# Pairwise bilinear embedding interactions followed by a three-layer top network

A Trainium2 kernel in raw Bass, and a series of changes to it. Each change is traced through the code, then its result is given.

The kernel handles 2048 rows in four blocks of 512. In each block Pool gathers rows of 32 tables into four `rows` slots, PE transposes them, and the scalar and vector engines split them into float32r high and low parts; PE multiplies these by pair weights for 256 duos, the vector engine multiplies by `xT`, and PE sums into `z_ps`. The weights are split once, during block 0: SP loads quads of four duos into two `w_raw` slots, the scalar engine copies them into `w_split_a` or `w_split_b`, and the vector engine (quads 0 to 31 and 58 to 63) or Pool (32 to 57) turns the upper 64 partitions into the low part. After the blocks, PE and the scalar engine run three dense layers on the stored sums and the dense inputs. Counting semaphores order the engines; `w_ready` counts split quads.

## The inputs

The reference program's inputs, by name, type and shape:

~~~text
dense_ctx: float32 [2048, 16]
ids: int32 [2048, 32]
tbl_0: float32 [1250, 64]
tbl_1: float32 [1000, 64]
tbl_2: float32 [1250, 64]
tbl_3: float32 [12500, 64]
tbl_4: float32 [1250, 64]
tbl_5: float32 [1250, 64]
tbl_6: float32 [125000, 64]
tbl_7: float32 [125000, 64]
tbl_8: float32 [1250, 64]
tbl_9: float32 [125000, 64]
tbl_10: float32 [1250, 64]
tbl_11: float32 [1250, 64]
tbl_12: float32 [12500, 64]
tbl_13: float32 [1000, 64]
tbl_14: float32 [12500, 64]
tbl_15: float32 [1250, 64]
tbl_16: float32 [12500, 64]
tbl_17: float32 [12500, 64]
tbl_18: float32 [1000, 64]
tbl_19: float32 [12500, 64]
tbl_20: float32 [1250, 64]
tbl_21: float32 [1000, 64]
tbl_22: float32 [1250, 64]
tbl_23: float32 [12500, 64]
tbl_24: float32 [1250, 64]
tbl_25: float32 [1000, 64]
tbl_26: float32 [1250, 64]
tbl_27: float32 [1250, 64]
tbl_28: float32 [1000, 64]
tbl_29: float32 [1250, 64]
tbl_30: float32 [1000, 64]
tbl_31: float32 [1000, 64]
W_top1: float32 [512, 512]
b_top1: float32 [512]
W_top2: float32 [512, 256]
b_top2: float32 [256]
W_top3: float32 [256, 1]
L0_rec_W: float32 [496, 64, 64]
~~~

## The kernel

This version passes the check below.

~~~python
from contextlib import ExitStack
import concourse.bass as bass
import concourse.mybir as mybir
import numpy as np
F32 = mybir.dt.float32
F32R = mybir.dt.float32r
I32 = mybir.dt.int32
ALU = mybir.AluOpType
ACT = mybir.ActivationFunctionType
F, D, P = 32, 64, 128
BATCH, BLK = 2048, 512
NBLK = BATCH // BLK
TB = BLK // P
DUO = 2 * D
NPAIR = F * (F - 1) // 2
NM = F // 2
GROUPS = list(range(F - 2, -1, -1))
DUOS = [(i, m) for i in GROUPS for m in sorted(range((i + 1) // 2, NM), reverse=i == 0)]
NDUO = len(DUOS)
NUNIT = NDUO // 2
NQUAD = NDUO // 4
QCH = 16
NCH = NQUAD // QCH
NGRP = len(GROUPS)
FIRST = {i: next(d for d, (g, _) in enumerate(DUOS) if g == i) for i in GROUPS}
LAST = {i: max(d for d, (g, _) in enumerate(DUOS) if g == i) for i in GROUPS}
LAST_UNIT = {m: max(d for d, (_, k) in enumerate(DUOS) if k == m) // 2 for m in range(NM)}
NROWS = 4
NWRAW = 2
NPROD = 4
NLEFT = 3
NTWICE = 3
LAG = 4
W_AHEAD = 3
W_PART = 3 * 4 * QCH
W_POOL = (32, 58)
F_VECTOR = 22
def pair_index(i, j):
    return i * F - i * (i + 1) // 2 + (j - i - 1)
def halves(d):
    i, m = DUOS[d]
    return [pair_index(i, j) if j > i else None for j in (2 * m, 2 * m + 1)]
EMPTY = [d for d in range(NDUO) if halves(d)[0] is None]
def loads(n):
    order = sorted(range(4 * n, 4 * n + 4), key=lambda d: DUOS[d][1]) if DUOS[4 * n][0] == 0 else range(4 * n, 4 * n + 4)
    runs = []
    for c, p in enumerate(h for d in order for h in halves(d)):
        if p is None:
            continue
        if runs and runs[-1][0] + runs[-1][2] == c and runs[-1][1] + runs[-1][2] == p:
            runs[-1][2] += 1
        else:
            runs.append([c, p, 1])
    return [(c * D, p, k) for c, p, k in runs]
def pieces(n):
    if DUOS[4 * n][0] == 0:
        return [(DUO * k + D * (halves(4 * n + k)[0] is None), DUO * (3 - k) + D * (halves(4 * n + k)[0] is None),
                 DUO - D * (halves(4 * n + k)[0] is None)) for k in range(4)]
    spans = []
    for c, _, k in loads(n):
        if spans and spans[-1][0] + spans[-1][2] == c:
            spans[-1][2] += k * D
        else:
            spans.append([c, c, k * D])
    return spans
def z_row(d):
    return d // (4 * QCH), 32 * (d % 4) + 2 * (d // 4 % QCH)
def twice_slots():
    slots, place = {}, 0
    for i in GROUPS:
        slots[i] = place % NTWICE
        place += 2 if i in (8, 5) else 1
    return slots
SLOT = twice_slots()
def before_in_ring(slots, order, x):
    at = order.index(x)
    for k in range(at - 1, at - 1 - len(order), -1):
        if slots[order[k]] == slots[x]:
            return (0 if k >= 0 else -1), order[k]
def block_steps():
    before = {d: [] for d in range(NDUO)}
    at = 0
    for i in GROUPS[2:]:
        _, user = before_in_ring(SLOT, GROUPS, i)
        free = FIRST[min(i + 2, F - 2)] if user != i + 2 else FIRST[i + 1]
        if i % 2 == 1:
            at_lo = min(at + 4, FIRST[i])
            before[at_lo].append(("lo", i // 2, 0))
            free = max(free, min(at_lo + 4, FIRST[i]))
        at = max(at, free)
        before[at].append(("f", i, 0))
        if i % 2 == 0 and i > 0:
            before[at].append(("x", i // 2 - 1, 0))
    for at, kind, v in ((4, "x", NM - 1), (6, "lo", NM - 1), (8, "f", F - 2), (8, "x", NM - 2),
                        (11, "lo", NM - 2), (13, "f", F - 3)):
        before[FIRST[0] + at].append((kind, v, 1))
    steps = []
    for d in range(NDUO):
        steps += before[d] + [("left", d, 0)]
        n, rest = divmod(d - 3 - LAG, 4)
        if rest == 0:
            steps.append(("sum", n % NQUAD, 0 if n >= 0 else -1))
    return steps
PROLOGUE = [("x", NM - 1, 0), ("lo", NM - 1, 0), ("f", F - 2, 0),
            ("x", NM - 2, 0), ("lo", NM - 2, 0), ("f", F - 3, 0)]
STEPS = block_steps()
def steps_of(first, last):
    steps = [s for s in STEPS if not (first and s[2] < 0) and not (last and s[2] > 0)]
    if last:
        steps += [(kind, v, 0) for kind, v, o in STEPS if o < 0]
    return (PROLOGUE if first else []) + steps
F_UPPER = {m: max(0, min(F - 1 - F_VECTOR, F - 1 - (2 * m + 2))) for m in range(NM)}
F_COUNT = {i: F - 1 - i for i in GROUPS}
X_COUNT = {m: NM - m for m in range(NM)}
X_AT = {v: sum(k == "left" for k, _, _ in STEPS[:at]) for at, (kind, v, o) in enumerate(STEPS) if (kind, o) == ("x", 0)}
TOP_STEPS = [(1, 0), (1, 1), (2, 0), (1, 2), (2, 1), (3, 0), (1, 3), (2, 2), (3, 1), (2, 3), (3, 2), (3, 3)]
def wait(engine, semaphore, value):
    if not isinstance(value, int) or value > 0:
        engine.wait_ge(semaphore, value)
def over_blocks(engine, body):
    body(0, True, False)
    with engine.Fori(1, NBLK - 1) as b:
        body(b, False, False)
    body(NBLK - 1, False, True)
def build(nc, t):
    H1, H2 = t["W_top2"].shape
    ND = t["dense_ctx"].shape[1]
    K1, K2 = H1 // P, H2 // P
    tables = [t[f"tbl_{f}"] for f in range(F)]
    w_top1 = t["W_top1"]
    z_dram = nc.dram_tensor("z_dram", (NBLK, P, NCH, BLK), F32, kind="Internal").ap()
    w1_dram = nc.dram_tensor("w1_dram", (P, NCH, H1), F32, kind="Internal").ap()
    dense_dram = nc.dram_tensor("dense_dram", (ND, NBLK, BLK), F32, kind="Internal").ap()
    assert ND == len(EMPTY)
    with ExitStack() as ctx:
        sb = lambda name, shape, dt=F32: ctx.enter_context(nc.sbuf_tensor(name, shape, dt))
        ps = lambda name, shape: ctx.enter_context(nc.psum_tensor(name, shape, F32))
        sem = lambda name: ctx.enter_context(nc.semaphore(name))
        ident = sb("ident", [P, P])
        pick = sb("pick", [P, 64])
        w_raw = sb("w_raw", [P, NWRAW, 4 * DUO])
        xT = sb("xT", [P, NM, BLK])
        x_parts = sb("x_parts", [P, 2, BLK], F32R)
        x_twice = sb("x_twice", [P, NTWICE, 2, BLK], F32R)
        rows = sb("rows", [P, NROWS, TB, 2, D])
        prod = sb("prod", [P, NPROD, 2, BLK])
        z_out = sb("z_out", [P, BLK])
        ids_now = sb("ids_now", [P, TB, F], I32)
        with nc.sbuf_tensor("w_split_a", [P, W_PART, DUO], F32R) as w_a, \
                nc.sbuf_tensor("w_split_b", [P, NDUO - W_PART, DUO], F32R) as w_b:
            pass
        w1 = sb("w1", [P, NCH, H1])
        w2 = sb("w2", [P, K1, H2])
        w3 = sb("w3", [P, K2])
        b1 = sb("b1", [P, K1])
        b2 = sb("b2", [P, K2])
        zT = sb("zT", [P, NBLK, NCH, BLK])
        h1T = sb("h1T", [P, 2, K1, BLK])
        h2T = sb("h2T", [P, 2, K2, BLK])
        y_sb = sb("y_sb", [1, BATCH])
        N_TOP_IN = 5
        def w_cols(d, a, e):
            part, d = (w_a, d) if d < W_PART else (w_b, d - W_PART)
            return part[:, :, :].rearrange("p d c -> p (d c)")[:, DUO * d + a:DUO * d + e]
        left = ps("left", [P, 2 * NLEFT, BLK])
        z_ps = ps("z_ps", [P, BLK])
        x_ps = ps("x_ps", [P, BLK])
        h1_ps, h2_ps, y_ps = left[:, 0:2, :], left[:, 2:4, :], left[0:1, 4, :]
        dense = z_out[:, 0:BATCH // P * ND].rearrange("p (t k) -> p t k", k=ND)
        dense_ps = left[0:ND, 0:NBLK, :]
        denseT = prod[0:ND, 2:4, :, :].rearrange("k a b n -> k (a b) n")
        first_ids_loaded = sem("first_ids_loaded")
        ids_loaded = sem("ids_loaded")
        const_set = sem("const_set")
        consts = sem("consts")
        w_zeroed = sem("w_zeroed")
        rows_loaded = [sem(f"rows_loaded{r}") for r in range(NROWS)]
        w_loaded = [sem(f"w_loaded{r}") for r in range(NWRAW)]
        w_hi = sem("w_hi")
        w_ready = sem("w_ready")
        pairs_begun = sem("pairs_begun")
        x_in_psum = sem("x_in_psum")
        x_ready = sem("x_ready")
        x_hi = sem("x_hi")
        x_lo = sem("x_lo")
        f_ready = sem("f_ready")
        left_done = sem("left_done")
        prod_ready = sem("prod_ready")
        sum_done = sem("sum_done")
        z_copied = sem("z_copied")
        z_stored = sem("z_stored")
        w1_moved = sem("w1_moved")
        top_in = sem("top_in")
        zT_in = [sem(f"zT_in{b}") for b in range(NBLK)]
        dense_in = sem("dense_in")
        dense_in_psum = sem("dense_in_psum")
        denseT_ready = sem("denseT_ready")
        dense_stored = sem("dense_stored")
        dense_rows_in = [sem("dense_rows_in"), sem("last_dense_rows_in")]
        f_upper = sem("f_upper")
        h1_in_psum = sem("h1_in_psum")
        h1_ready = sem("h1_ready")
        h2_in_psum = sem("h2_in_psum")
        h2_ready = sem("h2_ready")
        y_in_psum = sem("y_in_psum")
        y_ready = sem("y_ready")
        y_out = sem("y_out")
        block = ctx.enter_context(nc.Block())
        @block.sync
        def _(sp):
            def store_z(b, c):
                sp.wait_ge(z_copied, NCH * b + c + 1)
                sp.dma_start(z_dram[b, :, c, :], z_out[:, :]).then_inc(z_stored, 16)
            sp.dma_start(ids_now[:, :, :], t["ids"].rearrange("(t p) f -> p t f", p=P)[:, 0:TB, :]).then_inc(first_ids_loaded, 16)
            sp.dma_start(dense[:, :, :], t["dense_ctx"].rearrange("(t p) k -> p t k", p=P)).then_inc(dense_in, 16)
            for n in range(NQUAD):
                if n == NWRAW:
                    sp.wait_ge(denseT_ready, 1)
                    sp.dma_start(dense_dram[:, :, :], denseT).then_inc(dense_stored, 16)
                if n >= NWRAW:
                    sp.wait_ge(w_ready, n - NWRAW + 1)
                for c, p, k in loads(n):
                    for half in (0, D):
                        sp.dma_start(w_raw[half:half + D, n % NWRAW, c:c + k * D].rearrange("d (p e) -> d p e", e=D),
                                     t["L0_rec_W"][p:p + k, :, :].rearrange("p d e -> d p e")).then_inc(w_loaded[n % NWRAW], 16)
                if n % QCH == 8 and n > QCH:
                    store_z(0, n // QCH - 1)
            store_z(0, NCH - 1)
            for c in range(NCH):
                for d in range(4 * QCH * c, 4 * QCH * (c + 1)):
                    _, r = z_row(d)
                    lower, upper = halves(d)
                    if lower is None:
                        k = NPAIR + EMPTY.index(d)
                        sp.dma_start(w1_dram[r:r + 1, c, :], w_top1[k:k + 1, :]).then_inc(w1_moved, 16)
                        sp.dma_start(w1_dram[r + 1:r + 2, c, :], w_top1[upper:upper + 1, :]).then_inc(w1_moved, 16)
                    else:
                        sp.dma_start(w1_dram[r:r + 2, c, :], w_top1[lower:lower + 2, :]).then_inc(w1_moved, 16)
                store_z(1, c)
            with sp.Fori(2, NBLK - 1) as b:
                for c in range(NCH):
                    store_z(b, c)
            for c in range(NCH - 1):
                store_z(NBLK - 1, c)
            sp.wait_ge(left_done, NDUO * (NBLK - 1) + W_PART)
            sp.wait_ge(w1_moved, 16 * (NDUO + len(EMPTY)))
            sp.wait_ge(z_stored, 16 * NCH * (NBLK - 1))
            sp.wait_ge(dense_stored, 16)
            sp.dma_start(w1[:, :, :], w1_dram[:, :, :]).then_inc(top_in, 16)
            for b in range(NBLK - 1):
                sp.dma_start(zT[:, b, :, :], z_dram[b, :, :, :]).then_inc(zT_in[b], 16)
            sp.dma_start(w2[:, :, :], t["W_top2"].rearrange("(k p) n -> p k n", p=P)).then_inc(top_in, 16)
            sp.dma_start(b1[:, :], t["b_top1"].rearrange("(k p) -> p k", p=P), allow_slow_non_contiguous=True).then_inc(top_in, 16)
            sp.dma_start(b2[:, :], t["b_top2"].rearrange("(k p) -> p k", p=P), allow_slow_non_contiguous=True).then_inc(top_in, 16)
            sp.dma_start(w3[:, :], t["W_top3"].rearrange("(k p) o -> p (k o)", p=P), allow_slow_non_contiguous=True).then_inc(top_in, 16)
            def dense_rows(b, e):
                for k, d in enumerate(EMPTY):
                    c, r = z_row(d)
                    sp.dma_start(zT[r:r + 1, b:e, c, :], dense_dram[k:k + 1, b:e, :]).then_inc(dense_rows_in[b // (NBLK - 1)], 16)
            for b in range(NBLK - 1):
                sp.wait_ge(zT_in[b], 16)
            dense_rows(0, NBLK - 1)
            store_z(NBLK - 1, NCH - 1)
            sp.wait_ge(z_stored, 16 * NCH * NBLK)
            sp.dma_start(zT[:, NBLK - 1, :, :], z_dram[NBLK - 1, :, :, :]).then_inc(zT_in[NBLK - 1], 16)
            sp.wait_ge(zT_in[NBLK - 1], 16)
            dense_rows(NBLK - 1, NBLK)
            sp.wait_ge(y_ready, NBLK)
            sp.dma_start(t["y"].rearrange("b o -> o b"), y_sb[:, :]).then_inc(y_out, 16)
            sp.wait_ge(y_out, 16)
        @block.gpsimd
        def _(pool):
            nc.gpsimd.memset(ident[:, :], 0.0).then_inc(const_set, 1)
            nc.gpsimd.memset(pick[:, :], 0.0).then_inc(const_set, 1)
            pool.wait_ge(const_set, 2)
            nc.gpsimd.affine_select(out=ident[:, :], in_=ident[:, :], compare_op=ALU.not_equal, fill=1.0,
                                    base=0, pattern=[[-1, P]], channel_multiplier=1).then_inc(consts, 1)
            pool.wait_ge(consts, 1)
            nc.gpsimd.memset(pick[0:D, 30:31], 1.0).then_inc(consts, 1)
            pool.wait_ge(consts, 2)
            nc.gpsimd.memset(pick[D:P, 31:32], 1.0).then_inc(consts, 1)
            ids = t["ids"].rearrange("(t p) f -> p t f", p=P)
            def split_w(n):
                pool.wait_ge(w_ready, n)
                pool.wait_ge(w_hi, n + 1)
                for to, at, k in pieces(n):
                    cols = w_cols(4 * n, to, to + k)[D:P, :]
                    last = nc.gpsimd.tensor_tensor(cols, w_raw[D:P, n % NWRAW, at:at + k], cols, ALU.subtract)
                last.then_inc(w_ready, 1)
            def body(b, first):
                w_next = W_POOL[0]
                if not first:
                    for r in range(NROWS):
                        pool.wait_ge(rows_loaded[r], 16 * 2 * TB * (NM // NROWS) * b)
                    pool.dma_start(ids_now[:, :, :], ids[:, bass.ds(b * TB, TB), :]).then_inc(ids_loaded, 16)
                    pool.wait_ge(ids_loaded, 16 * b)
                else:
                    pool.wait_ge(first_ids_loaded, 16)
                for s in range(NM):
                    m = NM - 1 - s
                    r = s % NROWS
                    if first and s >= NROWS:
                        w_end = min(W_POOL[1], (X_AT.get(m + NROWS, 0) - 1) // 4 + W_AHEAD)
                        if w_next < w_end:
                            for k in range(1, NROWS + 1):
                                pool.wait_ge(rows_loaded[(s - k) % NROWS], 16 * 2 * TB * ((s - k) // NROWS + 1))
                        while w_next < w_end:
                            split_w(w_next)
                            w_next += 1
                        if w_next > W_POOL[0]:
                            pool.wait_ge(w_ready, w_next)
                    wait(pool, x_in_psum, NM * b + s - NROWS + 1)
                    pool.sem_inc(pairs_begun, 1)
                    for f in (2 * m + 1, 2 * m):
                        for k in range(TB):
                            pool.indirect_dma_start(
                                rows[:, r, k, f % 2, :], None, tables[f],
                                bass.IndirectOffsetOnAxis(ap=ids_now[:, k, f:f + 1], axis=0),
                            ).then_inc(rows_loaded[r], 16)
                for r in range(NROWS if first else 0):
                    pool.wait_ge(rows_loaded[r], 16 * 2 * TB * NM // NROWS)
                while first and w_next < W_POOL[1]:
                    split_w(w_next)
                    w_next += 1
                if first:
                    pool.wait_ge(w_ready, W_POOL[1])
            body(0, True)
            with pool.Fori(1, NBLK) as b:
                body(b, False)
        @block.scalar
        def _(act):
            def split_w(n):
                count = sum(2 * len(loads(k)) for k in range(n % NWRAW, n + 1, NWRAW))
                act.wait_ge(w_loaded[n % NWRAW], 16 * count)
                for to, at, k in pieces(n):
                    last = nc.scalar.activation(w_cols(4 * n, to, to + k), w_raw[:, n % NWRAW, at:at + k], ACT.Copy)
                last.then_inc(w_hi, 1)
            def body(b0, first, final):
                w_next = 0
                for kind, v, o in steps_of(first, final):
                    b = b0 + o
                    if first and kind == "left" and v % 4 == 0:
                        while w_next < min(NQUAD, v // 4 + W_AHEAD):
                            split_w(w_next)
                            w_next += 1
                    if kind == "x":
                        wait(act, x_in_psum, NM * b + X_COUNT[v])
                        wait(act, prod_ready, NUNIT * b - NUNIT + LAST_UNIT[v] + 1)
                        nc.scalar.activation(xT[:, v, :], x_ps[:, :], ACT.Copy).then_inc(x_ready, 1)
                        wait(act, f_ready, NGRP * b + F_COUNT.get(2 * v + 2, 0))
                        wait(act, f_upper, (F - 1 - F_VECTOR) * b + F_UPPER[v])
                        nc.scalar.activation(x_parts[:, 0, :], x_ps[:, :], ACT.Copy).then_inc(x_hi, 1)
                    if kind == "f":
                        wait(act, x_lo, NM * b + X_COUNT[v // 2])
                        ob, user = before_in_ring(SLOT, GROUPS, v)
                        wait(act, left_done, NDUO * (b + ob) + LAST[user] + 1)
                        parts = x_parts[D * (v % 2):D * (v % 2) + D, :, :]
                        last = nc.scalar.activation(x_twice[0:D, SLOT[v], :, :], parts, ACT.Copy)
                        if v < F_VECTOR:
                            last = nc.scalar.activation(x_twice[D:P, SLOT[v], :, :], parts, ACT.Copy)
                        last.then_inc(f_ready, 1)
                    if kind == "sum" and v % QCH == QCH - 1:
                        c = v // QCH
                        wait(act, sum_done, NQUAD * b + v + 1)
                        wait(act, z_stored, 16 * (NCH * b + c))
                        nc.scalar.activation(z_out[:, :], z_ps[:, :], ACT.Copy).then_inc(z_copied, 1)
            act.wait_ge(dense_in_psum, 1)
            nc.scalar.activation(denseT, dense_ps, ACT.Copy).then_inc(denseT_ready, 1)
            over_blocks(act, body)
            act.wait_ge(top_in, 16 * N_TOP_IN)
            for layer, b in TOP_STEPS:
                if layer == 1:
                    for q in range(K1):
                        act.wait_ge(h1_in_psum, K1 * b + q + 1)
                        if b >= 2:
                            act.wait_ge(h2_in_psum, K2 * (b - 1))
                        nc.scalar.activation(h1T[:, b % 2, q, :], h1_ps[:, (K1 * b + q) % 2, :], ACT.Relu,
                                             bias=b1[:, q:q + 1]).then_inc(h1_ready, 1)
                if layer == 2:
                    for q in range(K2):
                        act.wait_ge(h2_in_psum, K2 * b + q + 1)
                        if b >= 2:
                            act.wait_ge(y_in_psum, b - 1)
                        nc.scalar.activation(h2T[:, b % 2, q, :], h2_ps[:, (K2 * b + q) % 2, :], ACT.Relu,
                                             bias=b2[:, q:q + 1]).then_inc(h2_ready, 1)
                if layer == 3:
                    act.wait_ge(y_in_psum, b + 1)
                    nc.scalar.activation(y_sb[:, b * BLK:(b + 1) * BLK], y_ps, ACT.Copy).then_inc(y_ready, 1)
        @block.vector
        def _(dve):
            for d in EMPTY:
                last = nc.vector.memset(w_cols(d, 0, D).bitcast(F32), 0.0)
            last.then_inc(w_zeroed, 1)
            def split_w(n):
                if n == W_POOL[1]:
                    dve.wait_ge(w_ready, n)
                dve.wait_ge(w_hi, n + 1)
                for to, at, k in pieces(n):
                    cols = w_cols(4 * n, to, to + k)[D:P, :]
                    last = nc.vector.tensor_tensor(cols, w_raw[D:P, n % NWRAW, at:at + k], cols, ALU.subtract)
                last.then_inc(w_ready, 1)
            def body(b0, first, final):
                w_next = 0
                for kind, v, o in steps_of(first, final):
                    b = b0 + o
                    if first and kind == "left" and v % 4 == 0:
                        while w_next < min(NQUAD, v // 4 + W_AHEAD):
                            if not W_POOL[0] <= w_next < W_POOL[1]:
                                split_w(w_next)
                            w_next += 1
                    if kind == "f" and v >= F_VECTOR:
                        wait(dve, x_hi, NM * b + X_COUNT[v // 2])
                        wait(dve, x_lo, NM * b + X_COUNT[v // 2])
                        ob, user = before_in_ring(SLOT, GROUPS, v)
                        wait(dve, left_done, NDUO * (b + ob) + LAST[user] + 1)
                        nc.vector.tensor_copy(x_twice[D:P, SLOT[v], :, :],
                                              x_parts[D * (v % 2):D * (v % 2) + D, :, :]).then_inc(f_upper, 1)
                    if kind == "lo":
                        wait(dve, x_hi, NM * b + X_COUNT[v])
                        wait(dve, f_upper, (F - 1 - F_VECTOR) * b + F_UPPER[v])
                        nc.vector.tensor_tensor(x_parts[:, 1, :], x_ps[:, :], x_parts[:, 0, :],
                                                ALU.subtract).then_inc(x_lo, 1)
                    if kind == "left" and v % 2 == 1:
                        u = v // 2
                        m0, m1 = DUOS[v - 1][1], DUOS[v][1]
                        wait(dve, left_done, NDUO * b + v + 1)
                        wait(dve, x_ready, NM * b + X_COUNT[min(m0, m1)])
                        if first and u == 2:
                            dve.wait_ge(dense_stored, 16)
                        wait(dve, sum_done, NQUAD * b + (u - NPROD) // 2 + 1)
                        if m0 == m1:
                            other = xT[:, m0:m0 + 1, :].to_broadcast([P, 2, BLK])
                        else:
                            step = m1 - m0
                            other = xT[:, m0:m1 + 1:step, :] if step > 0 else xT[:, m0:m1 - 1 if m1 else None:step, :]
                        nc.vector.tensor_tensor(prod[:, u % NPROD, :, :], left[:, 2 * (u % NLEFT):2 * (u % NLEFT) + 2, :],
                                                other, ALU.mult).then_inc(prod_ready, 1)
            over_blocks(dve, body)
        @block.tensor
        def _(pe):
            pe.wait_ge(consts, 3)
            def body(b0, first, final):
                for kind, v, o in steps_of(first, final):
                    b = b0 + o
                    if kind == "x":
                        s = NM - 1 - v
                        wait(pe, rows_loaded[s % NROWS], 16 * 2 * TB * (NM // NROWS * b + s // NROWS + 1))
                        wait(pe, x_ready, NM * b + X_COUNT[v] - 1)
                        wait(pe, x_lo, NM * b + X_COUNT[v] - 1)
                        for k in range(TB):
                            both = rows[:, s % NROWS, k, :, :].rearrange("p f d -> p (f d)")
                            last = nc.tensor.transpose(x_ps[:, k * P:(k + 1) * P], both, ident[:, :])
                        last.then_inc(x_in_psum, 1)
                    if kind == "left":
                        i, u = DUOS[v][0], v // 2
                        if v == FIRST[i]:
                            wait(pe, f_ready, NGRP * b + F_COUNT[i])
                            if i >= F_VECTOR:
                                wait(pe, f_upper, (F - 1 - F_VECTOR) * b + F_COUNT[i])
                        if first and v % 4 == 0:
                            pe.wait_ge(w_ready, v // 4 + 1)
                        if v % 2 == 0:
                            ob, user = before_in_ring([k % NLEFT for k in range(NUNIT)], list(range(NUNIT)), u)
                            wait(pe, prod_ready, NUNIT * (b + ob) + user + 1)
                        place = 2 * (u % NLEFT) + v % 2
                        for part in range(2):
                            last = nc.tensor.matmul(left[:, place, :], w_cols(v, 0, DUO),
                                                    x_twice[:, SLOT[i], part, :], start=part == 0, stop=part == 1)
                        last.then_inc(left_done, 1)
                    if kind == "sum":
                        wait(pe, prod_ready, NUNIT * b + 2 * v + 2)
                        k = v % QCH
                        if k == 0:
                            wait(pe, z_copied, NCH * b + v // QCH)
                        for q in range(4):
                            last = nc.tensor.matmul(z_ps[32 * q:32 * q + 32, :], pick[:, 30 - 2 * k:62 - 2 * k],
                                                    prod[:, (2 * v + q // 2) % NPROD, q % 2, :],
                                                    start=k == 0, stop=k == QCH - 1)
                        last.then_inc(sum_done, 1)
            pe.wait_ge(dense_in, 16)
            for k in range(BATCH // P):
                last = nc.tensor.transpose(dense_ps[:, k // TB, k % TB * P:(k % TB + 1) * P], dense[:, k, :], ident[:, :])
            last.then_inc(dense_in_psum, 1)
            pe.wait_ge(denseT_ready, 1)
            over_blocks(pe, body)
            pe.wait_ge(top_in, 16 * N_TOP_IN)
            for layer, b in TOP_STEPS:
                if layer == 1:
                    pe.wait_ge(dense_rows_in[b // (NBLK - 1)], 16 * ND)
                    for q in range(K1):
                        n = K1 * b + q
                        if n >= 2:
                            pe.wait_ge(h1_ready, n - 1)
                        for c in range(NCH):
                            last = nc.tensor.matmul(h1_ps[:, n % 2, :], w1[:, c, q * P:(q + 1) * P], zT[:, b, c, :],
                                                    start=c == 0, stop=c == NCH - 1)
                        last.then_inc(h1_in_psum, 1)
                if layer == 2:
                    pe.wait_ge(h1_ready, K1 * (b + 1))
                    for q in range(K2):
                        n = K2 * b + q
                        if n >= 2:
                            pe.wait_ge(h2_ready, n - 1)
                        for c in range(K1):
                            last = nc.tensor.matmul(h2_ps[:, n % 2, :], w2[:, c, q * P:(q + 1) * P], h1T[:, b % 2, c, :],
                                                    start=c == 0, stop=c == K1 - 1)
                        last.then_inc(h2_in_psum, 1)
                if layer == 3:
                    pe.wait_ge(h2_ready, K2 * (b + 1))
                    if b:
                        pe.wait_ge(y_ready, b)
                    for c in range(K2):
                        last = nc.tensor.matmul(y_ps, w3[:, c:c + 1], h2T[:, b % 2, c, :], start=c == 0, stop=c == K2 - 1)
                    last.then_inc(y_in_psum, 1)
def kernel(**inputs):
    import concourse.bacc as bacc
    from concourse.bass_utils import run_bass_kernel_spmd
    nc = bacc.Bacc("TRN2", target_bir_lowering=False, num_devices=1)
    arrays, tensors = {}, {}
    for name, value in inputs.items():
        a = np.ascontiguousarray(value)
        arrays[f"in_{name}"] = a
        tensors[name] = nc.dram_tensor(f"in_{name}", a.shape, mybir.dt.from_np(a.dtype), kind="ExternalInput").ap()
    tensors["y"] = nc.dram_tensor("out_y", (BATCH, 1), F32, kind="ExternalOutput").ap()
    build(nc, tensors)
    result = run_bass_kernel_spmd(nc, [arrays], core_ids=[0])
    return result.results[0]["out_y"]
~~~

## The check

Each version is built for the chip and then run in the instruction-level simulator with its race detector on. The run must end, and the outputs must be finite and agree with the reference within bounds. A version can fail by a data race (a PSUM bank conflict among them), a semaphore race, a deadlock, NaN or inf, wrong values, a read of memory that it has not written, or a refusal by the build. The simulator fills memory that was never written with NaN and refuses most reads of bytes that still belong to an earlier tile.

## Change 1, to the kernel above

~~~diff
--- before.py
+++ after.py
@@ -33,7 +33,7 @@
 LAG = 4
 W_AHEAD = 3
 W_PART = 3 * 4 * QCH
-W_POOL = (32, 58)
+W_VECTOR = 32
 F_VECTOR = 22
 def pair_index(i, j):
     return i * F - i * (i + 1) // 2 + (j - i - 1)
@@ -288,7 +288,7 @@
                     last = nc.gpsimd.tensor_tensor(cols, w_raw[D:P, n % NWRAW, at:at + k], cols, ALU.subtract)
                 last.then_inc(w_ready, 1)
             def body(b, first):
-                w_next = W_POOL[0]
+                w_next = W_VECTOR
                 if not first:
                     for r in range(NROWS):
                         pool.wait_ge(rows_loaded[r], 16 * 2 * TB * (NM // NROWS) * b)
@@ -300,15 +300,9 @@
                     m = NM - 1 - s
                     r = s % NROWS
                     if first and s >= NROWS:
-                        w_end = min(W_POOL[1], (X_AT.get(m + NROWS, 0) - 1) // 4 + W_AHEAD)
-                        if w_next < w_end:
-                            for k in range(1, NROWS + 1):
-                                pool.wait_ge(rows_loaded[(s - k) % NROWS], 16 * 2 * TB * ((s - k) // NROWS + 1))
-                        while w_next < w_end:
+                        while w_next < (X_AT.get(m + NROWS, 0) - 1) // 4 + W_AHEAD:
                             split_w(w_next)
                             w_next += 1
-                        if w_next > W_POOL[0]:
-                            pool.wait_ge(w_ready, w_next)
                     wait(pool, x_in_psum, NM * b + s - NROWS + 1)
                     pool.sem_inc(pairs_begun, 1)
                     for f in (2 * m + 1, 2 * m):
@@ -317,13 +311,9 @@
                                 rows[:, r, k, f % 2, :], None, tables[f],
                                 bass.IndirectOffsetOnAxis(ap=ids_now[:, k, f:f + 1], axis=0),
                             ).then_inc(rows_loaded[r], 16)
-                for r in range(NROWS if first else 0):
-                    pool.wait_ge(rows_loaded[r], 16 * 2 * TB * NM // NROWS)
-                while first and w_next < W_POOL[1]:
+                while first and w_next < NQUAD:
                     split_w(w_next)
                     w_next += 1
-                if first:
-                    pool.wait_ge(w_ready, W_POOL[1])
             body(0, True)
             with pool.Fori(1, NBLK) as b:
                 body(b, False)
@@ -392,8 +382,6 @@
                 last = nc.vector.memset(w_cols(d, 0, D).bitcast(F32), 0.0)
             last.then_inc(w_zeroed, 1)
             def split_w(n):
-                if n == W_POOL[1]:
-                    dve.wait_ge(w_ready, n)
                 dve.wait_ge(w_hi, n + 1)
                 for to, at, k in pieces(n):
                     cols = w_cols(4 * n, to, to + k)[D:P, :]
@@ -404,9 +392,8 @@
                 for kind, v, o in steps_of(first, final):
                     b = b0 + o
                     if first and kind == "left" and v % 4 == 0:
-                        while w_next < min(NQUAD, v // 4 + W_AHEAD):
-                            if not W_POOL[0] <= w_next < W_POOL[1]:
-                                split_w(w_next)
+                        while w_next < min(W_VECTOR, v // 4 + W_AHEAD):
+                            split_w(w_next)
                             w_next += 1
                     if kind == "f" and v >= F_VECTOR:
                         wait(dve, x_hi, NM * b + X_COUNT[v // 2])
~~~

The change gives the vector engine quads below W_VECTOR and Pool all the rest, and drops Pool's rows_loaded and closing w_ready waits around split_w. Two things are to be checked: whether Pool's split_w is free of conflict with gathers into rows still in flight, and whether Pool reaches each split_w without first waiting for an x_in_psum count that itself needs that quad's w_ready.

For s up to 15 `X_AT` is at most 90, so the inner bound is at most 25 and Pool's first split is quad 32, directly behind the s = 15 gathers. Pool's last `x_in_psum` wait, for 12, covers `rows_loaded[3]` only to 384, the s = 11 gathers; those of s = 15 end at 512. `w_ready` at 32 and `w_hi` at 33 come at duos 116 and 120, while PE first needs the s = 15 rows at duo 182. Each Q7 core takes 16 partitions, counted from the operand's first one. The gather's `ids_now` operand starts at 0, so core 4 reads partitions 64 to 79; `w_raw[D:P, ...]` starts at 64, so core 0 reads them. The Trainium skill's GPSIMD Engine Reference says consecutive Pool instructions are no barrier between Q7 cores. Two cores reading the same 16 partitions at once can corrupt data.

`x_in_psum` at 12 needs `w_ready` at 23 only. Quad 63 does close a circle: Pool awaits `w_hi` 64, the scalar engine first awaits `x_in_psum` 17, and PE awaits `rows_loaded[0]` 640, gathers behind Pool's quad 63. Quad 32 comes earlier.

Verdict: it fails with a data race.

Result: the version failed with a data race.

~~~text
RaceCondition: Serialization hazard (Pool instruction with Q7 core 4 reading SBUF partitions 64-79 then Pool instruction with Q7 core 0 reading SBUF partitions 64-79): the earlier instruction completes at semaphore $108 >= 512 and engine Pool has only waited for $108 >= 384 when the current instruction issues; two Q7 cores both reading, or both writing, the same 16 SBUF partitions at the same time can corrupt data and hang the Pool engine (seen on trn2 hardware). Make the Pool engine wait for the earlier instruction's completion before it issues the current one.
Earlier instruction:
[cut]
~~~

## Change 2, to the kernel above

~~~diff
--- before.py
+++ after.py
@@ -322,8 +322,6 @@
                 while first and w_next < W_POOL[1]:
                     split_w(w_next)
                     w_next += 1
-                if first:
-                    pool.wait_ge(w_ready, W_POOL[1])
             body(0, True)
             with pool.Fori(1, NBLK) as b:
                 body(b, False)
~~~

The change removes Pool's wait for w_ready to reach W_POOL[1] at the end of its first block, so Pool enters its loop directly after its last split_w. Two things are to be checked: whether every later user of that quad's w_raw slot and w_split columns is ordered by its own w_ready wait, and whether Pool's next ids_now load and gathers are independent of that split_w.

Pool's last split is quad 57, in `w_raw` slot 57 % 2 = 1 and in `w_split_b`. SP refills that slot for quad 59 after `w_ready` at 58, the vector engine starts quad 58 after `dve.wait_ge(w_ready, n)` at 58, and PE reads duo 228 after `w_ready` at 58. Each of these later users is ordered by its own wait.

Pool's loop begins with `rows_loaded` at 512, already met before the splits, then `ids_loaded` at 16, which counts only the index load, then `x_in_psum` at 13. PE raises that 13 before duo 110, with `w_ready` at 28. None of these counts quad 57's completion.

The bytes are disjoint, but the partitions are not. Each Q7 core takes 16 partitions, counted from the operand's first one. The split's operands start at partition 64, so core 0 reads 64 to 79; the first gather's `ids_now[:, k, f:f + 1]` spans 128 partitions, so core 4 reads 64 to 79. The Trainium skill's GPSIMD Engine Reference states that a core starts the next Pool instruction when its own share is done. Core 4 can therefore read beside core 0, and two cores reading the same 16 partitions at once can corrupt data.

Verdict: it fails with a data race.

Result: the version failed with a data race.

~~~text
RaceCondition: Serialization hazard (Pool instruction with Q7 core 0 reading SBUF partitions 64-79 then Pool instruction with Q7 core 4 reading SBUF partitions 64-79): the earlier instruction is Pool instruction #166 and engine Pool is only synchronized with Pool instructions through #165 when the current instruction issues; two Q7 cores both reading, or both writing, the same 16 SBUF partitions at the same time can corrupt data and hang the Pool engine (seen on trn2 hardware). Make the Pool engine wait for the earlier instruction's completion before it issues the current one.
Earlier instruction:
[cut]
~~~

## Change 3, to the kernel above

~~~diff
--- before.py
+++ after.py
@@ -33,7 +33,6 @@
 LAG = 4
 W_AHEAD = 3
 W_PART = 3 * 4 * QCH
-W_POOL = (32, 58)
 F_VECTOR = 22
 def pair_index(i, j):
     return i * F - i * (i + 1) // 2 + (j - i - 1)
@@ -280,15 +279,7 @@
             pool.wait_ge(consts, 2)
             nc.gpsimd.memset(pick[D:P, 31:32], 1.0).then_inc(consts, 1)
             ids = t["ids"].rearrange("(t p) f -> p t f", p=P)
-            def split_w(n):
-                pool.wait_ge(w_ready, n)
-                pool.wait_ge(w_hi, n + 1)
-                for to, at, k in pieces(n):
-                    cols = w_cols(4 * n, to, to + k)[D:P, :]
-                    last = nc.gpsimd.tensor_tensor(cols, w_raw[D:P, n % NWRAW, at:at + k], cols, ALU.subtract)
-                last.then_inc(w_ready, 1)
             def body(b, first):
-                w_next = W_POOL[0]
                 if not first:
                     for r in range(NROWS):
                         pool.wait_ge(rows_loaded[r], 16 * 2 * TB * (NM // NROWS) * b)
@@ -299,16 +290,6 @@
                 for s in range(NM):
                     m = NM - 1 - s
                     r = s % NROWS
-                    if first and s >= NROWS:
-                        w_end = min(W_POOL[1], (X_AT.get(m + NROWS, 0) - 1) // 4 + W_AHEAD)
-                        if w_next < w_end:
-                            for k in range(1, NROWS + 1):
-                                pool.wait_ge(rows_loaded[(s - k) % NROWS], 16 * 2 * TB * ((s - k) // NROWS + 1))
-                        while w_next < w_end:
-                            split_w(w_next)
-                            w_next += 1
-                        if w_next > W_POOL[0]:
-                            pool.wait_ge(w_ready, w_next)
                     wait(pool, x_in_psum, NM * b + s - NROWS + 1)
                     pool.sem_inc(pairs_begun, 1)
                     for f in (2 * m + 1, 2 * m):
@@ -317,13 +298,6 @@
                                 rows[:, r, k, f % 2, :], None, tables[f],
                                 bass.IndirectOffsetOnAxis(ap=ids_now[:, k, f:f + 1], axis=0),
                             ).then_inc(rows_loaded[r], 16)
-                for r in range(NROWS if first else 0):
-                    pool.wait_ge(rows_loaded[r], 16 * 2 * TB * NM // NROWS)
-                while first and w_next < W_POOL[1]:
-                    split_w(w_next)
-                    w_next += 1
-                if first:
-                    pool.wait_ge(w_ready, W_POOL[1])
             body(0, True)
             with pool.Fori(1, NBLK) as b:
                 body(b, False)
@@ -392,8 +366,6 @@
                 last = nc.vector.memset(w_cols(d, 0, D).bitcast(F32), 0.0)
             last.then_inc(w_zeroed, 1)
             def split_w(n):
-                if n == W_POOL[1]:
-                    dve.wait_ge(w_ready, n)
                 dve.wait_ge(w_hi, n + 1)
                 for to, at, k in pieces(n):
                     cols = w_cols(4 * n, to, to + k)[D:P, :]
@@ -405,8 +377,7 @@
                     b = b0 + o
                     if first and kind == "left" and v % 4 == 0:
                         while w_next < min(NQUAD, v // 4 + W_AHEAD):
-                            if not W_POOL[0] <= w_next < W_POOL[1]:
-                                split_w(w_next)
+                            split_w(w_next)
                             w_next += 1
                     if kind == "f" and v >= F_VECTOR:
                         wait(dve, x_hi, NM * b + X_COUNT[v // 2])
~~~

The change deletes Pool's split_w and the waits around it, and lets the vector engine split all NQUAD quads without its wait at W_POOL[1]. Two things are to be checked: whether the vector engine reaches each split_w before any wait that depends on that quad's w_ready, and whether Pool's remaining waits on rows_loaded and x_in_psum still order every reuse of ids_now and rows.

The vector engine calls `split_w(n)` for n of 2 and more at the left step of duo 4(n - 2), ahead of that step's waits. Its earlier products need `left_done` up to 4(n - 2), for which PE needs `w_ready` at n - 2; its `f` and `lo` waits name duos and x steps that come earlier in `STEPS`. The split itself waits for `w_hi` at n + 1. The scalar engine raises that after SP's load, which waits for `w_ready` at n - 1, the split of quad n - 2. SP's `z_copied` waits ahead of quads 25, 41 and 57 need sums whose steps stand at duos 67, 131 and 195, before those quads' splits at 92, 156 and 220. Quad n thus never waits on itself. All 64 increments come from one engine whose queue is strict FIFO, so `w_ready` at n + 1 means quads 0 to n, and no hand-over remains at 58.

Pool overwrites `ids_now` in block b only after all four `rows_loaded` reach 128 * 4 * b = 512b, so every gather of the block before has finished. A `rows` slot is reused after `x_in_psum` at 16b + s - 3, which PE raises with the transposes of the gathers four places earlier. Both orders stand without the deleted lines.

Verdict: it passes the check.

Result: the version passed the check.

## Change 4, to the kernel above

~~~diff
--- before.py
+++ after.py
@@ -317,13 +317,6 @@
                                 rows[:, r, k, f % 2, :], None, tables[f],
                                 bass.IndirectOffsetOnAxis(ap=ids_now[:, k, f:f + 1], axis=0),
                             ).then_inc(rows_loaded[r], 16)
-                for r in range(NROWS if first else 0):
-                    pool.wait_ge(rows_loaded[r], 16 * 2 * TB * NM // NROWS)
-                while first and w_next < W_POOL[1]:
-                    split_w(w_next)
-                    w_next += 1
-                if first:
-                    pool.wait_ge(w_ready, W_POOL[1])
             body(0, True)
             with pool.Fori(1, NBLK) as b:
                 body(b, False)
@@ -405,8 +398,7 @@
                     b = b0 + o
                     if first and kind == "left" and v % 4 == 0:
                         while w_next < min(NQUAD, v // 4 + W_AHEAD):
-                            if not W_POOL[0] <= w_next < W_POOL[1]:
-                                split_w(w_next)
+                            split_w(w_next)
                             w_next += 1
                     if kind == "f" and v >= F_VECTOR:
                         wait(dve, x_hi, NM * b + X_COUNT[v // 2])
~~~

The change removes Pool's split_w loop and waits after its gathers and lets the vector engine split every quad, leaving Pool's in-loop split_w code in place. Two things are to be checked: whether w_end stays at or below W_POOL[0] at every s, so that no quad is split twice, and whether the vector engine's own increments satisfy its w_ready wait at W_POOL[1].

The remaining Pool code starts with `w_next = W_POOL[0]` = 32. At s = 4 to 6 `w_end` is 2; from s = 7 the values of `X_AT` are 4, 9, 16, 24, 32, 42, 56, 72 and 90, which give 3, 5, 6, 8, 10, 13, 16, 20 and 25. None exceeds 32, so neither the splits nor the wait under `if w_next > W_POOL[0]` is emitted. Only the vector engine splits, each quad once.

Its `dve.wait_ge(w_ready, n)` stands before quad 58, at duo 224. Quads 0 to 57 precede it in the same strict FIFO queue and give 58 increments, so the wait passes once quad 57 is done. No quad waits on itself: SP loads quad n after `w_ready` at n - 1, the scalar engine raises `w_hi` to n + 1, and the products before duo 4(n - 2) need only quads below n - 2. The total is 64, in quad order, which serves PE and SP.

The deleted `rows_loaded` waits for 512 stand again at the top of Pool's loop for b = 1, before `ids_now` is overwritten.

Verdict: it passes the check.

Result: the version passed the check.

## Change 5, on top of change 4

~~~diff
--- before.py
+++ after.py
@@ -317,6 +317,11 @@
                                 rows[:, r, k, f % 2, :], None, tables[f],
                                 bass.IndirectOffsetOnAxis(ap=ids_now[:, k, f:f + 1], axis=0),
                             ).then_inc(rows_loaded[r], 16)
+                for r in range(NROWS if first else 0):
+                    pool.wait_ge(rows_loaded[r], 16 * 2 * TB * NM // NROWS)
+                while first and w_next < W_POOL[1]:
+                    split_w(w_next)
+                    w_next += 1
             body(0, True)
             with pool.Fori(1, NBLK) as b:
                 body(b, False)
@@ -385,8 +390,6 @@
                 last = nc.vector.memset(w_cols(d, 0, D).bitcast(F32), 0.0)
             last.then_inc(w_zeroed, 1)
             def split_w(n):
-                if n == W_POOL[1]:
-                    dve.wait_ge(w_ready, n)
                 dve.wait_ge(w_hi, n + 1)
                 for to, at, k in pieces(n):
                     cols = w_cols(4 * n, to, to + k)[D:P, :]
~~~

The change restores Pool's rows_loaded waits and split_w loop after the gathers, and removes the vector engine's w_ready wait at W_POOL[1], while that engine still calls split_w for every quad. Two things are to be checked: whether each quad's upper half in w_split_a or w_split_b is subtracted exactly once, and whether w_ready at n + 1 means that quads 0 to n are split.

In the version it starts from, the vector engine splits quads 0 to 63. The restored loop starts at `w_next` = 32, since `w_end` never exceeds 25, and makes Pool split quads 32 to 57 as well. Pool's `rows_loaded` waits at 512 settle its gathers but say nothing about weights. For quad 32, in `w_split_a` because duos 128 to 131 lie below 192, Pool waits for `w_ready` at 32 and `w_hi` at 33. The vector engine's own split of that quad waits for `w_hi` at 33 and raises `w_ready` to 33 or beyond. A count of 32 stands for quads 0 to 31, so Pool reads and rewrites columns that the vector engine may be writing.

`w_ready` gets 64 + 26 = 90 increments from two engines. Once quad 32 has counted twice, 34 no longer shows that quad 33 is split, and SP or PE may go on too soon. Pool also enters its loop with quad 57's split unawaited. Both faults lie behind Pool's first split, so the race on quad 32 is met first.

Verdict: it fails with a data race.

Result: the version failed with a data race.

~~~text
RaceCondition: Single-core race (core 0)
READ(w_split_a) without proper synchronization with prior op WRITE(w_split_a) which is DVE instruction #137, but this READ is only synchronized with DVE instructions through #134.
Prior Instruction I-3096 : DVE TensorTensor wait:S[w_hi]>=33 out=[dt.float32r@w_split_a_set+1589248:[[24576, 64], [1, 512]]] in=[dt.float32@w_raw_set+65536:[[1024, 64], [1, 512]], dt.float32r@w_split_a_set+1589248:[[24576, 64], [1, 512]]] op=AluOpType.subtract  update:S[w_ready]++1
Current Instruction I-1073 :  PL TensorTensor wait:S[w_hi]>=33 out=[dt.float32r@w_split_a_set+1589248:[[24576, 64], [1, 512]]] in=[dt.float32@w_raw_set+65536:[[1024, 64], [1, 512]], dt.float32r@w_split_a_set+1589248:[[24576, 64], [1, 512]]] op=AluOpType.subtract  update:S[w_ready]++1
~~~

## Change 6, to the kernel above

~~~diff
--- before.py
+++ after.py
@@ -392,8 +392,6 @@
                 last = nc.vector.memset(w_cols(d, 0, D).bitcast(F32), 0.0)
             last.then_inc(w_zeroed, 1)
             def split_w(n):
-                if n == W_POOL[1]:
-                    dve.wait_ge(w_ready, n)
                 dve.wait_ge(w_hi, n + 1)
                 for to, at, k in pieces(n):
                     cols = w_cols(4 * n, to, to + k)[D:P, :]
~~~

The change removes the vector engine's wait for w_ready to reach W_POOL[1] before its first split_w after Pool's range. Two things are to be checked: whether the chain through SP's w_ready wait, w_loaded and w_hi alone holds that split_w behind Pool's last one, and whether w_ready at n + 1 still tells PE and SP that quads 0 to n are split.

Pool's last split is quad 57, which takes `w_ready` from 57 to 58. The vector engine's next split is quad 58, called at duo 224, and it now waits only for `w_hi` at 59. The scalar engine gives that after `w_loaded[0]` covers quad 58, and SP issues those loads after `w_ready` at 58 - 2 + 1 = 57. A count of 57 means quad 56 is split. The vector engine's earlier products need `left_done` at 224, for which PE needs `w_ready` at 56. The chain ends one quad short: Pool's quad 57 and the vector engine's quad 58 can run together.

Both then increment `w_ready`. SP's wait for 58 guards the load of quad 59 into slot 59 % 2 = 1, the slot that quad 57 is read from. That 58 may be Pool's increment or the vector engine's, arriving before Pool's. In the second case SP refills slot 1 while Pool still reads it, and PE's wait at duo 228 passes with quad 57 unsplit. The value 58 no longer identifies its event, so the semaphore itself races.

Verdict: it fails with a semaphore race.

Result: the version failed with a semaphore race.

~~~text
SemaphoreRace: DVE (I-3314) increments semaphore 112:w_ready from 58 to 59 and is not ordered after SP (I-270)'s wait for it >= 58, which can be met by Pool (I-1150) (incremented it to 58) and also by this update: on hardware the wait may pass after either.
~~~
